# A change to a kernel

A Trainium2 kernel in raw Bass. Each change is traced through the code before it is run; then its result is given, and at the end why.

## The inputs

From the reference program:

~~~python
kernel_name = 'mk_adaln_d1_jaxref_r8_ac5a52'
~~~

The reference program's inputs, by name, type and shape:

~~~text
L0_attn_x: float32 [4, 1024, 128]
L0_attn_omega: float32 [64, 64]
L0_attn_wq: float32 [1024, 128]
L0_attn_wk: float32 [1024, 128]
L0_attn_wv: float32 [1024, 128]
L0_attn_wo: float32 [128, 1024]
L0_attn_bo: float32 [128]
L0_ffn_wg: float32 [128, 8]
L0_ffn_w1: float32 [8, 128, 512]
L0_ffn_b1: float32 [8, 512]
L0_ffn_w2: float32 [8, 512, 128]
L0_ffn_b2: float32 [8, 128]
L0_c: float32 [4, 128]
L0_wmod: float32 [128, 768]
~~~

## The kernel

This version passes the check below. Parts that the changes do not touch are left out, as marked.

~~~python
from contextlib import ExitStack
import concourse.bass as bass
from concourse import mybir
F32 = mybir.dt.float32
F32R = mybir.dt.float32r
BF16 = mybir.dt.bfloat16
I32 = mybir.dt.int32
U32 = mybir.dt.uint32
ALU = mybir.AluOpType
ACT = mybir.ActivationFunctionType
AX = mybir.AxisListType.X
P = 128
def build(nc, x, omega, wq, wk, wv, wo, bo, wg, w1, b1, w2, b2, cond, wmod, out):
    B, S, D = x.shape
# ... lines 15 to 18 left out
    E, _, HID = w1.shape
    KH = HID // P
    N = B * S
    NCH = N // P
# ... lines 23 to 27 left out
    NG = NSL // GS
    RW = D + 3
# ... lines 30 to 37 left out
    with ExitStack() as ctx:
# ... lines 39 to 41 left out
        def sem(name):
            if name not in sems:
                sems[name] = ctx.enter_context(nc.semaphore(name))
            return sems[name]
# ... lines 46 to 49 left out
        x_sb = sb("x_sb", [P, NCH * D])
# ... lines 51 to 54 left out
        ident = sb("ident", [P, P])
# ... lines 56 to 65 left out
        b1_col = sb("b1_col", [P, E * KH])
# ... lines 67 to 80 left out
        psum = [ctx.enter_context(nc.psum_tensor(f"bank{i}", [P, 512], F32)) for i in range(8)]
# ... lines 82 to 90 left out
        def moments(dve, tag, src, st, mv, var, n):
# ... lines 92 to 95 left out
            dve.tensor_scalar(var[:], mv[:, 1:2], 1e-5, None, ALU.add).then_inc(sem(tag + "_var"), 1)
# ... lines 97 to 102 left out
        def first_norm(dve, n, par):
            dve.wait_ge(sem("hT_in"), times(n - 1))
            dve.wait_ge(sem("ln1_rstd"), n + 1)
            dve.tensor_scalar(xn[par][:], x_sb[:, bass.ds(n * D, D)], mv1[:, 0:1], rs1[:, 0:1],
                              ALU.subtract, ALU.mult).then_inc(sem("xn_ready"), 1)
        def by_pairs(w, half):
            return w[:].rearrange("p (z t m) -> p t z m", z=2, m=M)[:, half * 4:half * 4 + 4]
        def attention():
            with ExitStack() as tmp:
# ... lines 112 to 134 left out
                x2_now = tsb("x2_now", [P, D])
# ... lines 136 to 143 left out
                prob = tsb("prob", [P, E])
                total = tsb("total", [P, 1])
                both = tsb("both", [P, 1])
# ... lines 147 to 162 left out
                silu_b = tsb("silu_b", [P, B, P])
                wmod_sb = tsb("wmod_sb", [P, 6 * D])
                b1_nat = tsb("b1_nat", [E * KH, P])
# ... lines 166 to 172 stand in the diff
                    done = ("x_begun", "kv_loaded", "later_loads")[min(i, 2)]
                    eng.dma_start(x_sb[:, first * D:(first + n) * D].rearrange("p (c d) -> p c d", d=D),
                                  x_v[:, first:first + n, :]).then_inc(sem(done), 16)
# ... lines 176 to 189 left out
                def on_steps(eng, step):
                    for c in range(0, NCH + 2):
# ... lines 192 to 194 left out
                def live(c, ahead=0):
                    return not isinstance(c, int) or 0 <= c + ahead < NCH
                with nc.Block(no_gpsimd_drain=True) as block:
                    @block.tensor
                    def _(pe):
                        def project(kind, c, par):
# ... lines 201 to 206 left out
                            if isinstance(c, int) and c == -1:
                                pe.wait_ge(sem("wT_split"), SPLIT[w] + 2)
# ... lines 209 to 274 left out
                        def state_gain(g, c, par, j):
# ... lines 276 to 284 left out
                            else:
                                pe.wait_ge(sem("gain0_out"), c + 1)
                                if live(c, 2):
                                    pe.wait_ge(sem("hT_out"), c + 3)
# ... lines 289 to 297 left out
                        def attended_T(half, c):
# ... lines 299 to 303 left out
                            for j in range(4):
                                t = half * 4 + j
                                mm = pe.transpose(psum[BANK[kind]][:, j * P:(j + 1) * P],
                                                  att[:, 2 * t:2 * t + 2, :].rearrange("p a b -> p (a b)"), ident[:])
                            mm.then_inc(sem(kind + "_in"), 1)
                        def small():
                            pe.wait_ge(sem("silu_ready"), 1)
                            pe.transpose(psum[7][:, 0:B], c_silu[:], ident[0:B, 0:B]).then_inc(sem("small_filled"), 1)
# ... lines 312 to 314 left out
                            pe.matmul(psum[7][:, 64:64 + B], wmod_sb[:, D:2 * D], siluT[:], start=True, stop=True).then_inc(sem("mod_filled"), 1)
                            pe.wait_ge(sem("s_om"), 32)
                            pe.transpose(psum[6][:, 0:P], om_blk[:], ident[:]).then_inc(sem("small_filled"), 1)
# ... lines 318 to 327 stand in the diff
                            mm.then_inc(sem("mod_filled"), 1)
                        def weights(n):
                            k, half = WEIGHTS[n]
                            if n >= 4:
                                pe.wait_ge(sem("wT_split"), n - 3)
                            src = w_nat[k[-1]]
                            for j in range(4):
                                t = half * 4 + j
                                o = weight_bank(n)[:, j * P:(j + 1) * P]
                                if k in "qkv":
                                    mm = pe.transpose(o, src[:, t, :], ident[:])
                                else:
                                    mm = pe.matmul(o, src[:, t, :], omT_blk[:], start=True, stop=True)
                            mm.then_inc(sem("wT_filled"), 1)
                        def closing_weights():
                            pe.wait_ge(sem("wo_loaded"), 32)
                            for half in range(2):
                                for j in range(4):
# ... lines 346 to 353 stand in the diff
                            else:
                                pe.wait_ge(sem("hT_out"), n)
                            pe.wait_ge(sem("xn_ready"), n + 1)
                            pe.transpose(psum[7][:, 0:P], xn[n][:], ident[:]).then_inc(sem("hT_in"), 1)
                        def opening():
                            pe.wait_ge(sem("ident_ready"), 2)
                            for i in range(16):
                                pe.transpose(psum[7][:, 0:P], ident[:], ident[:])
                            pe.wait_ge(sem("wq_loaded"), 16)
                            weights(0)
                            weights(1)
                            small()
                            first_T(0)
# ... lines 367 to 372 stand in the diff
                            pe.wait_ge(sem("kv_loaded"), 48)
# ... lines 374 to 396 stand in the diff
                        def routing_T(c, par):
                            if c <= NCH:
                                pe.wait_ge(sem("o2_out"), c)
                            pe.wait_ge(sem("h2_ready"), c - 1)
                            pe.transpose(psum[BANK["h2T"]][:, 0:P], h2_cur[par][:, 0:D], ident[:]).then_inc(sem("h2T_in"), 1)
# ... lines 402 to 404 left out
                        def routing_rank(c):
                            o = psum[BANK["rank"]]
                            if c < NCH:
# ... lines 408 to 411 left out
                        def add_heads(c):
                            pe.wait_ge(sem("attT0_out"), c)
                            pe.wait_ge(sem("attT1_out"), c)
                            if c < NCH:
# ... lines 416 to 419 left out
                        def closing_steps():
                            c, par = NCH, NCH % 2
                            attend_state(1, c - 1, 1 - par, CPB - 1)
                            keep_busy(6)
                            attend(1, c - 1, 1 - par, CPB - 1)
                            keep_busy(12)
                            attended_T(0, c)
                            attended_T(1, c)
                            keep_busy(4)
                            add_heads(c)
                            routing_T(c, par)
# ... lines 431 to 437 stand in the diff
                            keep_busy(8)
                            routing_rank(c)
                            keep_busy(48)
                        def step(c, b, j):
                            if isinstance(c, int) and c >= NCH:
                                if c == NCH:
# ... lines 444 to 448 left out
                            last = live(c, -2)
                            if front:
# ... lines 451 to 458 stand in the diff
                                project("k0", c, nxt)
                                project("k1", c, nxt)
# ... lines 461 to 472 left out
                            if last:
# ... lines 474 to 477 left out
                            if last:
                                routing_logits(c)
                            if live(c, 2):
                                pe.wait_ge(sem("gain0_out"), c + 1)
                                pe.wait_ge(sem("xn_ready"), c + 3)
                                pe.transpose(psum[BANK["hT"]][:, 0:P], xn[par][:], ident[:]).then_inc(sem("hT_in"), 1)
# ... lines 484 to 486 left out
                            if c == 0:
                                pe.wait_ge(sem("woT_ready"), 2)
# ... lines 489 to 502 left out
                    def _(act):
                        def squares(k, c):
                            act.wait_ge(sem(f"norm_{k}_ready"), c + 1)
                            for half in range(2):
                                act.wait_ge(sem(f"{k}{half}_in"), c + 2)
                                act.activation(square[k][:, half * 512:(half + 1) * 512], psum[half][:],
                                               ACT.Square).then_inc(sem(f"{k}{half}_out"), 1)
                        def exps(k, c, nxt):
                            act.wait_ge(sem(f"p{k}0_out"), c + 2)
                            act.wait_ge(sem(f"p{k}1_out"), c + 2)
                            if k == "q":
                                act.wait_ge(sem("tq1_in"), times(c))
                            else:
                                act.wait_ge(sem("gain1_in"), times(c))
                            act.activation(phi[k][nxt][:], expo[k][:], ACT.Exp).then_inc(sem(f"phi_{k}_ready"), 1)
                        def shift_scale(c, b, j, par):
# ... lines 519 to 523 left out
                            act.activation(h_hi[par][:], rows, ACT.Identity, bias=sa_col[:, own],
                                           scale=ca_col[:, own]).then_inc(sem("hT_out"), 1)
# ... lines 526 to 530 left out
                        def weight_hi(n):
                            k, half = WEIGHTS[n]
                            act.wait_ge(sem("wT_filled"), n + 1)
                            act.copy(by_pairs(wT_hi[k], half), weight_bank(n)[:].rearrange("p (t z m) -> p t z m", z=2, m=M)).then_inc(sem("wT_hi_done"), 1)
                        def modulation_out(m):
                            act.wait_ge(sem("mod_filled"), m + 2)
                            if MODS[m] is cb_b:
                                act.activation(MODS[m][:, 0:B * D], psum[MOD_BANK[m]][:], ACT.Copy, bias=1.0).then_inc(sem("mod_used"), 1)
                            else:
                                act.copy(MODS[m][:, 0:B * D], psum[MOD_BANK[m]][:]).then_inc(sem("mod_used"), 1)
                        def opening():
# ... lines 542 to 548 left out
                            weight_hi(0)
                            weight_hi(1)
                            act.wait_ge(sem("small_used"), 2)
# ... lines 552 to 576 stand in the diff
                            front, back, tail = live(c, 1), live(c), live(c, -1)
                            def features_T_out(k, half):
                                act.wait_ge(sem(f"t{k}{half}_in"), c + 1)
# ... lines 580 to 586 left out
                            last = live(c, -2)
                            if front:
                                squares("q", c)
# ... lines 590 to 592 left out
                            if front:
                                squares("k", c)
# ... lines 595 to 612 left out
                            if last:
                                act.wait_ge(sem("choose_step"), 4 * (c - 1) - 1)
                                act.wait_ge(sem("weight_step"), times(4 * (c - 2)))
                                act.activation(prob[:], below[:], ACT.Exp, accum_out=total[:]).then_inc(sem("prob_ready"), 1)
# ... lines 617 to 623 left out
                    def _(dve):
                        def sum_squares(k, c):
                            dve.wait_ge(sem(f"{k}1_out"), c + 2)
                            dve.tensor_reduce(norm[k][:], square[k][:].rearrange("p (h d) -> p h d", d=DH), AX,
                                              ALU.add).then_inc(sem(f"norm_{k}_ready"), 1)
# ... lines 629 to 637 left out
                        def weight_lo(n):
                            k, half = WEIGHTS[n]
                            dve.wait_ge(sem("wT_hi_done"), n + 1)
                            dve.tensor_tensor(by_pairs(wT_lo[k], half), weight_bank(n)[:].rearrange("p (t z m) -> p t z m", z=2, m=M),
                                              by_pairs(wT_hi[k], half).bitcast(F32), ALU.subtract).then_inc(sem("wT_split"), 1)
                        def condition(n):
                            if n == 0:
                                dve.wait_ge(sem("c_exp"), 1)
                                dve.tensor_scalar(c_sig[:], c_sig[:], 1.0, None, ALU.add).then_inc(sem("d_chain"), 1)
                                dve.wait_ge(sem("d_chain"), 1)
                                dve.reciprocal(c_sig[:], c_sig[:]).then_inc(sem("d_chain"), 1)
                                dve.wait_ge(sem("d_chain"), 2)
                                dve.tensor_tensor(c_silu[:], c_nat[:], c_sig[:], ALU.mult).then_inc(sem("silu_ready"), 1)
                                return
                            if n == 1:
                                dve.wait_ge(sem("small_filled"), 1)
                                dve.tensor_copy(siluT[:], psum[7][:, 0:B]).then_inc(sem("small_used"), 1)
                            if n == 2:
                                dve.wait_ge(sem("mod_filled"), 1)
                                dve.tensor_copy(sa_col[:, 0:B], psum[7][:, 0:B])
                                dve.tensor_scalar(ca_col[:, 0:B], psum[7][:, 64:64 + B], 1.0, None, ALU.add).then_inc(sem("small_used"), 1)
                                dve.wait_ge(sem("small_filled"), 2)
# ... lines 660 to 663 left out
                        def bound_gate(m):
                            t = (ga_b, gb_b)[m]
                            g = t[:, 0:B * D]
# ... lines 667 to 673 stand in the diff
                            dve.wait_ge(sem("d_chain"), 3 * m + 4)
                            dve.scalar_tensor_tensor(out=g, in0=mag[:], scalar=0.5, in1=sgn[:], op0=ALU.max, op1=ALU.mult).then_inc(sem("d_chain"), 1)
                            dve.wait_ge(sem("d_chain"), 3 * m + 5)
                        def opening():
# ... lines 678 to 685 left out
                            weight_lo(0)
                            first_norm(dve, 0, 0)
                            condition(2)
                            weight_lo(1)
# ... lines 690 to 704 stand in the diff
                            exponent("q", 0, -1)
                            exponent("q", 1, -1)
                            exponent("k", 0, -1)
                            exponent("k", 1, -1)
                            first_norm(dve, 2, 0)
                        def step(c, b, j):
# ... lines 711 to 713 left out
                            def mask(z):
                                dve.wait_ge(sem(f"a{z}_in"), c + 1)
                                dve.tensor_tensor(scores[:].rearrange("p (g y i) t -> p y g (i t)", g=2, y=2)[:, z],
                                                  psum[BANK[f"a{z}"]][:].rearrange("p (g x) -> p g x", g=2),
                                                  within[:].rearrange("p i t -> p (i t)").unsqueeze(1).to_broadcast([P, 2, 4 * HALF]),
                                                  ALU.mult).then_inc(sem(f"a{z}_out"), 1)
                            def normalise(g, c):
                                for z in range(2):
                                    o = psum[BANK[f"o{z}"]][:, 0:4 * VW].rearrange("p (h w) -> p h w", w=VW)
                                    dve.wait_ge(sem(f"o{2 * g + z}_in"), c + 1)
                                    dve.tensor_scalar(den[g][:, z, :].unsqueeze(2), o[:, :, DH:VW], 1e-6, None, ALU.add)\
                                       .then_inc(sem("den_step"), 1)
                                dve.wait_ge(sem("den_step"), 6 * c + 3 * g + 2)
                                dve.reciprocal(rden[g][:], den[g][:]).then_inc(sem("den_step"), 1)
# ... lines 728 to 734 left out
                            def state_add(g):
# ... lines 736 to 740 left out
                                if j == 0:
                                    dve.tensor_scalar(mid[:, pairs, :], early, FEATURE_SCALE, None, ALU.mult).then_inc(done, 1)
                                else:
                                    dve.scalar_tensor_tensor(out=mid[:, pairs, :], in0=early, scalar=FEATURE_SCALE,
                                                             in1=state[par][:, pairs, :], op0=ALU.mult, op1=ALU.add).then_inc(done, 1)
# ... lines 746 to 750 left out
                            def choose():
# ... lines 752 to 762 left out
                                dve.tensor_scalar(hot[:, E:2 * E], iota_e[:], best_f[:, 1:2], -1.0, ALU.is_equal, ALU.mult)\
                                   .then_inc(sem("hot_ready"), 1)
                            def find_places():
                                n = c - 1
                                dve.wait_ge(sem("rank_in"), n)
                                dve.tensor_tensor(place[:], psum[BANK["rank"]][:, 0:2 * E], taken[:], ALU.add).then_inc(sem("slot_step"), 1)
                                dve.tensor_tensor(taken[:], psum[BANK["rank"]][:, 2 * E:4 * E], taken[:], ALU.add).then_inc(sem("rank_out"), 1)
                            def find_slots():
# ... lines 771 to 775 left out
                                dve.scalar_tensor_tensor(out=place[:], in0=over[:], scalar=float(SKIP), in1=place[:],
                                                         op0=ALU.mult, op1=ALU.add).then_inc(sem("slot_step"), 1)
                                dve.wait_ge(sem("slot_step"), 5 * n - 2)
                                dve.tensor_tensor(place[:], place[:], hot[:], ALU.mult).then_inc(sem("slot_step"), 1)
                                dve.wait_ge(sem("slot_step"), 5 * n - 1)
# ... lines 781 to 786 stand in the diff
                                dve.wait_ge(sem("norm2_step"), 3 * (c - 1))
                                dve.tensor_tensor(upd[1][:], upd[0][:], ga_b[:, own], ALU.mult).then_inc(sem("norm2_step"), 1)
                                dve.wait_ge(sem("norm2_step"), 3 * c - 2)
                                dve.tensor_tensor(x2_now[:], x_sb[:, n * D:c * D], upd[1][:], ALU.add).then_inc(sem("x2_ready"), 1)
                                dve.wait_ge(sem("x2_ready"), c)
                                moments(dve, "ln2", x2_now[:], st2, mv2, var2, c)
                                choose()
                                dve.wait_ge(sem("ln2_rstd"), c)
                                dve.tensor_scalar(xn2[:], x2_now[:], mv2[:, 0:1], rs2[:, 0:1], ALU.subtract, ALU.mult).then_inc(sem("norm2_step"), 1)
                                dve.wait_ge(sem("norm2_step"), 3 * c - 1)
                                dve.tensor_tensor(xm2[:], xn2[:], cb_b[:, own], ALU.mult).then_inc(sem("norm2_step"), 1)
# ... lines 798 to 800 left out
                                dve.tensor_tensor(h2_cur[nxt][:, 0:D], xm2[:], sb_b[:, own], ALU.add).then_inc(sem("h2_ready"), 1)
                                find_places()
                                find_slots()
                            last = live(c, -2)
# ... lines 805 to 825 left out
                            if last and c != NCH:
                                choose()
                            if back:
# ... lines 829 to 834 stand in the diff
                                exponent("k", 1, c)
                            if back:
                                normalise(0, c)
                            if tail:
                                dve.wait_ge(sem("x2_ready"), times(c - 1))
                                dve.wait_ge(sem("wo_in"), c)
                                dve.tensor_tensor(upd[0][:], psum[BANK["wo"]][:, 0:D], bo_b[:], ALU.add).then_inc(sem("wo_out"), 1)
                            if last and c != NCH:
                                find_slots()
                            if c == NCH:
                                last_norm(c)
                            elif c == NCH + 1:
                                dve.wait_ge(sem("w1_in0"), 16)
                                dve.tensor_copy(w1_hi[0], w1_nat[0][:]).then_inc(sem("w1_hi_done"), 1)
                                dve.wait_ge(sem("w1_hi_done"), 1)
                                dve.tensor_tensor(w1_lo[0], w1_nat[0][:], w1_hi[0].bitcast(F32), ALU.subtract).then_inc(sem("w1_split"), 1)
                            elif tail:
                                dve.wait_ge(sem("x2_ready"), c)
                                moments(dve, "ln2", x2_now[:], st2, mv2, var2, c)
# ... lines 854 to 856 left out
                    def _(pool):
                        def low(n):
                            pool.wait_ge(sem("hT_out"), n + 1)
                            pool.tensor_tensor(h_lo[n % 2][:], twice(h_full)[:, 0:P + HALF], twice(h_hi[n % 2])[:, 0:P + HALF].bitcast(F32), ALU.subtract).then_inc(sem("h_split"), 1)
                        def opening():
                            pool.memset(om_blk[:], 0.0).then_inc(sem("ident_ready"), 1)
                            pool.memset(ident[:], 0.0).then_inc(sem("p_chain"), 1)
                            pool.memset(causal[:], 1.0).then_inc(sem("p_chain"), 1)
                            pool.wait_ge(sem("p_chain"), 2)
                            pool.affine_select(out=ident[:], in_=ident[:], compare_op=ALU.not_equal, fill=1.0, base=0,
# ... lines 867 to 901 left out
                        def step(c, b, j):
                            par = j % 2
                            nxt = 1 - par
                            last = live(c, -2)
                            def find_weights():
                                n = c - 1
                                pool.wait_ge(sem("prob_ready"), n)
                                pool.tensor_tensor(both[:], prob[:, 0:1], prob[:, 1:2], ALU.add)
                                pool.tensor_scalar(total[:], total[:], 1e-9, None, ALU.mult).then_inc(sem("weight_step"), 1)
                                pool.wait_ge(sem("weight_step"), 4 * n - 3)
                                pool.tensor_scalar(both[:], both[:], total[:, 0:1], None, ALU.max).then_inc(sem("weight_step"), 1)
                                pool.wait_ge(sem("weight_step"), 4 * n - 2)
                                pool.tensor_tensor(both[:], both[:], inverse[:], ALU.pow).then_inc(sem("weight_step"), 1)
                                pool.wait_ge(sem("weight_step"), 4 * n - 1)
                                pool.tensor_scalar(h2_cur[par][:, D + 1:D + 3], prob[:, 0:2], both[:, 0:1], None, ALU.mult).then_inc(sem("weight_step"), 1)
                            def scatter():
                                pool.wait_ge(sem("weight_step"), 4 * (c - 1))
                                pool.wait_ge(sem("slot_ready"), c - 1)
                                for k in range(2):
                                    pool.indirect_dma_start(
                                        out=dispatched[:, :], in_=h2_cur[par][:], in_offset=None,
                                        out_offset=bass.IndirectOffsetOnAxis(ap=slot[par][:, k:k + 1].bitcast(U32), axis=0),
                                        bounds_check=2 * E * CAP - 1, oob_is_err=False).then_inc(sem(f"sent{par}"), 16)
                            if isinstance(c, int) and c == NCH:
                                pool.wait_ge(sem(f"sent{nxt}"), 32 * ((c - 1) >> 1))
                                pool.tensor_copy(h2_cur[nxt][:, D:D + 1], token[:, c - 1:c])
                                rstd(pool, "ln2", var2, rs2, c)
                                find_weights()
                                scatter()
                                pool.wait_ge(sem("x2_ready"), c)
                                pool.tensor_copy(x_sb[:, (c - 1) * D:c * D], x2_now[:])
                                return
                            if live(c, 3):
# ... lines 935 to 941 stand in the diff
                                own = bass.ds((b + (j - 1) // CPB) * D, D)
                                xs = x_sb[:, bass.ds(n * D, D)]
                                pool.wait_ge(sem("wo_out"), c)
                                pool.tensor_tensor(upd[1][:], upd[0][:], ga_b[:, own], ALU.mult).then_inc(sem("norm2_step"), 1)
                                pool.wait_ge(sem("norm2_step"), 3 * c - 2)
                                pool.tensor_tensor(x2_now[:], xs, upd[1][:], ALU.add).then_inc(sem("x2_ready"), 1)
                                rstd(pool, "ln2", var2, rs2, c)
                                pool.wait_ge(sem("x2_ready"), c)
                                pool.tensor_copy(xs, x2_now[:])
                                pool.wait_ge(sem("ln2_rstd"), c)
                                pool.tensor_scalar(xn2[:], x2_now[:], mv2[:, 0:1], rs2[:, 0:1], ALU.subtract, ALU.mult).then_inc(sem("norm2_step"), 1)
                                pool.wait_ge(sem("norm2_step"), 3 * c - 1)
                                pool.tensor_tensor(xm2[:], xn2[:], cb_b[:, own], ALU.mult).then_inc(sem("norm2_step"), 1)
# ... lines 955 to 957 left out
                                pool.tensor_copy(h2_cur[nxt][:, D:D + 1], token[:, bass.ds(n, 1)])
                                pool.tensor_tensor(h2_cur[nxt][:, 0:D], xm2[:], sb_b[:, own], ALU.add).then_inc(sem("h2_ready"), 1)
                            if last:
# ... lines 961 to 966 left out
                        for par in range(2):
                            pool.wait_ge(sem(f"sent{par}"), 16 * NCH)
                    @block.sync
                    def _(sp):
                        sp.dma_start(w_nat["q"][:], wq.rearrange("(j p) d -> p j d", p=P)).then_inc(sem("wq_loaded"), 16)
                        sp.wait_ge(sem("ident_ready"), 1)
                        for i in range(2):
                            sp.dma_start(om_blk[i * M:(i + 1) * M, i * DH:(i + 1) * DH], omega).then_inc(sem("s_om"), 16)
                        x_piece(sp, 1)
                        for k, w in (("k", wk), ("v", wv)):
                            sp.dma_start(w_nat[k][:], w.rearrange("(j p) d -> p j d", p=P)).then_inc(sem("kv_loaded"), 16)
                        sp.dma_start(wo_nat[:], wo).then_inc(sem("wo_loaded"), 16)
                        sp.dma_start(b1_nat[:], b1.rearrange("e (k p) -> (e k) p", p=P)).then_inc(sem("wo_loaded"), 16)
                        for i in range(2, len(X_PIECES)):
                            x_piece(sp, i)
                        sp.dma_start(b2_b[:], b2.rearrange("(a e) d -> a (e d)", a=1).to_broadcast([P, E * D])).then_inc(sem("later_loads"), 16)
                        sp.wait_ge(sem("blank_ready"), 1)
                        def two_at_most(n):
                            if n >= 2:
                                sp.wait_ge(sem(f"blanked{n % 2}"), n // 2 * 16)
# ... lines 987 to 992 left out
                        for e in range(2):
                            sp.dma_start(w1_nat[e][:], w1_rows[e * P:(e + 1) * P, :]).then_inc(sem(f"w1_in{e}"), 16)
                            sp.dma_start(w2_sb[e][:], w2_rows[:, e * KH:(e + 1) * KH, :]).then_inc(sem(f"w2_in{e}"), 16)
# ... lines 996 to 999 left out
        h2_cur = [sb(f"h2_cur{i}", [P, RW]) for i in range(2)]
# ... lines 1001 to 1003 left out
        def experts():
            with ExitStack() as tmp:
# ... lines 1006 to 1031 left out
                BY_PE = (3, 5, 7)
                def steps_before(i):
                    return 2 * i - sum(k < i for k in BY_PE)
                def first_rows(eng, k, part):
                    tiles = slice(part * FIRST, (part + 1) * FIRST)
                    eng.dma_start(region[k][0][:, tiles, :], slot_rows[:, k * NG, tiles, :])\
                       .then_inc(sem("region_in0" if part else "first_in"), 16)
# ... lines 1039 to 1046 left out
                with nc.Block(no_gpsimd_drain=True) as block:
                    @block.sync
                    def _(sp):
                        def step(g, j, w, e):
                            par = j % 2
                            sp.wait_ge(sem("rows_ready"), times(g - 1))
                            if isinstance(g, int) and g == 2:
                                sp.wait_ge(sem("ids_ready"), 1)
                            if isinstance(g, int) and g == 0:
# ... lines 1056 to 1061 stand in the diff
                            if j % GPE == 0 and at_least(e, 1) and exists(e + 1):
                                sp.wait_ge(sem("w1_split"), e)
                                sp.dma_start(w1_nat[1 - w][:], w1_rows[bass.ds((e + 1) * P, P), :]).then_inc(sem(f"w1_in{1 - w}"), 16)
                        on_groups(sp, step)
                        for par in range(2):
                            sp.wait_ge(sem(f"y_stored{par}"), NG // 2 * 16 * GS)
                        for i in range(NPASS):
                            sp.dma_start(y_got[0][i][:], y_v[:, 0, i * HC:(i + 1) * HC, :]).then_inc(sem(f"y_loaded{i}"), 16)
                        for i in range(NPASS):
                            sp.wait_ge(sem("out_ready"), i + 1)
                            sp.dma_start(out_v[:, i * HC:(i + 1) * HC, :], x_pass(i)).then_inc(sem("out_stored"), 16)
                        sp.wait_ge(sem("out_stored"), 16 * NPASS)
                    @block.gpsimd
                    def _(pool):
                        def scatter(g, par):
                            last = isinstance(g, int) and g == NG - 1
                            if not last:
                                pool.wait_ge(sem("y_out"), g + 1)
                            for t in range(GS):
                                if last:
# ... lines 1082 to 1090 left out
                    def _(pe):
                        def down(g, par, w):
# ... lines 1093 to 1095 left out
                            last = isinstance(g, int) and g == NG - 1
# ... lines 1097 to 1145 left out
                    def _(act):
                        for part in range(2):
                            first_rows(act, 1, part)
                        def step(g, j, w, e):
# ... lines 1150 to 1154 left out
                            for k in range(KH):
                                act.wait_ge(sem(f"hid{k}_in"), g + 1)
                                act.activation(hidden[par][:, k, :], psum[2 + k][:], ACT.Gelu,
                                               bias=b1_col[:, bass.ds(e * KH + k, 1)]).then_inc(sem(f"hid{k}_out"), 1)
                            if j % GPE == 1 and at_least(e, 1) and exists(e + 1):
                                act.wait_ge(sem("y_in"), g - 1)
                                act.dma_start(w2_sb[1 - w][:], w2_rows[:, bass.ds((e + 1) * KH, KH), :]).then_inc(sem(f"w2_in{1 - w}"), 16)
# ... lines 1162 to 1167 left out
                    def _(dve):
# ... lines 1169 to 1178 left out
                        def merge(g, j, par):
                            begun = 0
                            if isinstance(g, int) and g == 0:
                                begun = FIRST
                                dve.wait_ge(sem("first_in"), 32)
# ... lines 1184 to 1189 left out
                            def slot_weights():
                                of = second[:, bass.ds(g * GS, GS)]
                                dve.tensor_tensor(slot_weight[j][:], region[1][par][:, :, D + 2], of, ALU.mult).then_inc(sem("merge_step"), 1)
# ... lines 1193 to 1203 left out
                            dve.scalar_tensor_tensor(out=slot_id[j][:], in0=second[:, bass.ds(g * GS, GS)], scalar=float(N),
                                                     in1=rows[par][:, :, D], op0=ALU.mult, op1=ALU.add).then_inc(sem("ids_ready"), 1)
# ... lines 1206 to 1241 left out
                        for i in range(NPASS):
# ... lines 1243 to 1245 left out
                            if i in BY_PE:
                                dve.wait_ge(sem("pair_summed"), BY_PE.index(i) + 1)
                                both = psum[2 + BY_PE.index(i)][:].rearrange("p (c d) -> p c d", d=D)
                            else:
                                both = y0
                                dve.tensor_tensor(y0, y0, y1, ALU.add).then_inc(sem("combine_step"), 1)
                                dve.wait_ge(sem("combine_step"), steps_before(i) + 1)
                            dve.tensor_tensor(y0, both, gb_b[:, b * D:(b + 1) * D].unsqueeze(1).to_broadcast([P, HC, D]),
                                              ALU.mult).then_inc(sem("combine_step"), 1)
                            dve.wait_ge(sem("combine_step"), steps_before(i + 1))
                            dve.tensor_tensor(x_pass(i), x_pass(i), y0, ALU.add).then_inc(sem("out_ready"), 1)
# ... lines 1257 to 1278 left out
~~~

## The check

Each version is built for the chip and then run in the instruction-level simulator with its race detector on. The run must end, and the outputs must be finite and agree with the reference within bounds. A version can fail by a data race, a semaphore race, a deadlock, NaN or inf, wrong values, a read of memory that it has not written, or a refusal by the build. The simulator fills memory that was never written with NaN and refuses most reads of bytes that still belong to an earlier tile. The race detector takes semaphore waits and drains, with what follows from them, as order. Queue order serves between TensorE's matmuls and transposes, except in the row-tile case below; on another engine it does not order a compute instruction's write after an earlier compute instruction's read, whatever the distance. It also counts as data races, when nothing orders them, two engines on one PSUM bank and 32-partition quadrant, reads included; two matmuls from different row tiles of one tiling mode into one bank and quadrant; and two Pool instructions in which different Q7 cores both read or both write the same 16 partitions, the cores being counted from each operand's start partition. A wait on an engine's compute instruction covers its earlier compute instructions. Most reads of SBUF or PSUM bytes last written under another tensor's name are refused, padding included.

## Change 1, to the kernel above

~~~diff
--- before.py
+++ after.py
@@ -166,7 +166,7 @@
                 WEIGHTS = [(k, half) for k in ("q", "pq", "k", "v", "pk") for half in range(2)]
                 SPLIT = {k: 2 * i for i, k in enumerate(("q", "pq", "k", "v", "pk"))}
                 MODS = (ga_b, sb_b, cb_b, gb_b)
-                MOD_BANK = (6, 6, 2, 3)
+                MOD_BANK = (6, 6, 7, 6)
                 X_PIECES = ((0, 1), (1, 2), (3, 9), (12, 10), (22, 10))
                 def x_piece(eng, i):
                     first, n = X_PIECES[i]
@@ -318,10 +318,10 @@
                         def modulation(m):
                             if m == 0:
                                 pe.wait_ge(sem("small_used"), 4)
-                            elif m == 1:
-                                pe.wait_ge(sem("mod_used"), 1)
+                            elif m == 2:
+                                pe.wait_ge(sem("hT_out"), 2)
                             else:
-                                pe.wait_ge(sem("wT_split"), 7 + m)
+                                pe.wait_ge(sem("mod_used"), (m + 1) // 2)
                             for b in range(B):
                                 mm = pe.matmul(psum[MOD_BANK[m]][:, b * D:(b + 1) * D], silu_b[:, b, :],
                                                wmod_sb[:, (2 + m) * D:(3 + m) * D], start=True, stop=True)
@@ -346,8 +346,8 @@
                                     t = half * 4 + j
                                     mm = pe.transpose(psum[4 + half][:, j * P:(j + 1) * P], wo_nat[:, t * P:(t + 1) * P], ident[:])
                                 mm.then_inc(sem("woT_filled"), 1)
-                            pe.wait_ge(sem("mod_used"), 2)
-                            pe.transpose(psum[6][:, 0:E * KH], b1_nat[:], ident[0:E * KH, 0:E * KH]).then_inc(sem("small_filled"), 1)
+                            pe.wait_ge(sem("woT_ready"), 1)
+                            pe.transpose(psum[4][:, 0:E * KH], b1_nat[:], ident[0:E * KH, 0:E * KH]).then_inc(sem("small_filled"), 1)
                         def first_T(n):
                             if n == 0:
                                 pe.wait_ge(sem("small_used"), 2)
@@ -367,6 +367,7 @@
                             pe.wait_ge(sem("small_used"), 3)
                             weights(2)
                             weights(3)
+                            modulation(0)
                             pe.wait_ge(sem("h_split"), 1)
                             project("q0", -1, 0)
                             project("q1", -1, 0)
@@ -374,23 +375,22 @@
                             weights(4)
                             weights(5)
                             weights(6)
+                            weights(7)
+                            modulation(1)
                             project("k0", -1, 0)
                             project("k1", -1, 0)
-                            weights(7)
                             project("v0", -1, 0)
                             project("v1", -1, 0)
                             weights(8)
                             weights(9)
-                            modulation(0)
                             first_T(1)
                             project("pq0", -1, 0)
                             project("pq1", -1, 0)
-                            modulation(1)
+                            closing_weights()
                             project("pk0", -1, 0)
                             project("pk1", -1, 0)
                             modulation(2)
                             modulation(3)
-                            closing_weights()
                         def keep_busy(n):
                             for i in range(n):
                                 pe.transpose(psum[0][:, 0:P], ident[:], ident[:])
@@ -431,7 +431,7 @@
                             routing_logits(c)
                             routing_rank(c)
                             c, par = NCH + 1, 1 - par
-                            keep_busy(24)
+                            keep_busy(3)
                             routing_T(c, par)
                             keep_busy(2)
                             routing_logits(c)
@@ -451,8 +451,6 @@
                                 pe.wait_ge(sem("h_split"), c + 2)
                                 project("q0", c, nxt)
                                 project("q1", c, nxt)
-                            if c == 0:
-                                pe.wait_ge(sem("mod_used"), 4)
                             features_T("tq0", c, par)
                             features_T("tk0", c, par)
                             if front:
@@ -552,25 +550,25 @@
                             shift_scale(-2, -1, CPB - 2, 0)
                             weight_hi(2)
                             weight_hi(3)
-                            squares("q", -1)
+                            modulation_out(0)
                             weight_hi(4)
                             weight_hi(5)
+                            squares("q", -1)
                             weight_hi(6)
+                            weight_hi(7)
+                            modulation_out(1)
                             squares("k", -1)
-                            weight_hi(7)
                             values(-1, 0)
                             weight_hi(8)
                             weight_hi(9)
-                            modulation_out(0)
                             shift_scale(-1, -1, CPB - 1, 1)
                             exps("q", -1, 0)
-                            exps("k", -1, 0)
-                            modulation_out(1)
-                            modulation_out(2)
-                            modulation_out(3)
                             for half in range(2):
                                 act.wait_ge(sem("woT_filled"), half + 1)
                                 act.copy(woT[:, half * 4:half * 4 + 4, :].rearrange("p j d -> p (j d)"), psum[4 + half][:]).then_inc(sem("woT_ready"), 1)
+                            exps("k", -1, 0)
+                            modulation_out(2)
+                            modulation_out(3)
                         def step(c, b, j):
                             par = j % 2
                             nxt = 1 - par
@@ -667,7 +665,7 @@
                             dve.wait_ge(sem("mod_used"), 4)
                             if m == 0:
                                 dve.wait_ge(sem("small_filled"), 3)
-                                dve.tensor_copy(b1_col[:], psum[6][:, 0:E * KH])
+                                dve.tensor_copy(b1_col[:], psum[4][:, 0:E * KH])
                             dve.tensor_scalar(sgn[:], g, 0.0, -0.5, ALU.is_ge, ALU.add).then_inc(sem("d_chain"), 1)
                             dve.wait_ge(sem("d_chain"), 3 * m + 3)
                             dve.scalar_tensor_tensor(out=mag[:], in0=g, scalar=4.0, in1=sgn[:], op0=ALU.mult, op1=ALU.mult).then_inc(sem("d_chain"), 1)
@@ -690,15 +688,14 @@
                             condition(3)
                             weight_lo(2)
                             weight_lo(3)
-                            dve.wait_ge(sem("kv_loaded"), 48)
+                            weight_lo(4)
+                            weight_lo(5)
                             first_moments(dve, 1)
                             sum_squares("q", -1)
                             first_norm(dve, 1, 1)
-                            weight_lo(4)
-                            weight_lo(5)
                             weight_lo(6)
+                            weight_lo(7)
                             sum_squares("k", -1)
-                            weight_lo(7)
                             weight_lo(8)
                             weight_lo(9)
                             first_moments(dve, 2)
@@ -781,6 +778,17 @@
                                 dve.tensor_reduce(slot_f[:], place[:].rearrange("p (k e) -> p k e", e=E), AX, ALU.add).then_inc(sem("slot_step"), 1)
                                 dve.wait_ge(sem("slot_step"), 5 * n)
                                 dve.tensor_tensor(slot[par][:], slot_f[:], sign[:], ALU.mult).then_inc(sem("slot_ready"), 1)
+                            def last_weights():
+                                n = c - 1
+                                dve.wait_ge(sem("prob_ready"), n)
+                                dve.tensor_tensor(both[:], prob[:, 0:1], prob[:, 1:2], ALU.add)
+                                dve.tensor_scalar(total[:], total[:], 1e-9, None, ALU.mult).then_inc(sem("weight_step"), 1)
+                                dve.wait_ge(sem("weight_step"), 4 * n - 3)
+                                dve.tensor_scalar(both[:], both[:], total[:, 0:1], None, ALU.max).then_inc(sem("weight_step"), 1)
+                                dve.wait_ge(sem("weight_step"), 4 * n - 2)
+                                dve.reciprocal(both[:], both[:]).then_inc(sem("weight_step"), 1)
+                                dve.wait_ge(sem("weight_step"), 4 * n - 1)
+                                dve.tensor_scalar(h2_cur[par][:, D + 1:D + 3], prob[:, 0:2], both[:, 0:1], None, ALU.mult).then_inc(sem("weight_step"), 1)
                             def last_norm(c):
                                 n, own = c - 1, slice((B - 1) * D, B * D)
                                 dve.wait_ge(sem("wo_out"), c)
@@ -829,6 +837,8 @@
                                 state_add(1)
                             if front:
                                 exponent("k", 0, c)
+                            if c == NCH + 1:
+                                last_weights()
                             if last and c != NCH:
                                 find_places()
                             if front:
@@ -935,7 +945,7 @@
                                 rstd(pool, "ln1", var1, rs1, c + 4)
                             if live(c, 2):
                                 low(c + 2)
-                            if last:
+                            if last and c < NCH:
                                 find_weights()
                             if live(c, -1):
                                 n = c - 1
@@ -1056,6 +1066,8 @@
                                 for part in range(2):
                                     first_rows(sp, 0, part)
                                 return
+                            if g == 1:
+                                sp.wait_ge(sem("first_in"), 32)
                             for k in range(2):
                                 sp.dma_start(region[k][par][:], slot_rows[:, g + k * NG, :, :])\
                                   .then_inc(sem(f"region_in{par}"), 16)
~~~

### Trace

1. Hunks in diff order.
 - MOD_BANK: (6,6,2,3) becomes (6,6,7,6).
 - `modulation`: m=2 waits `hT_out` 2; m=1 and m=3 wait `mod_used` (m+1)//2.
 - `closing_weights`: the b1 transpose moves from bank 6 to bank 4, behind `woT_ready` 1.
 - PE opening: `modulation(0)`, `weights(7)`, `modulation(1)` and `closing_weights()` move earlier.
 - `keep_busy(24)` becomes 3 (bank 0 only).
 - PE step 0 loses its wait `mod_used` 4.
 - ACT opening: order follows the PE's, except that `weight_hi` 4 and 5 now stand before `squares("q", -1)`.
 - DVE `bound_gate`: b1 is read from bank 4.
 - DVE opening: wait `kv_loaded` 48 removed; `weight_lo` 4, 5, 7 move earlier.
 - DVE: new `last_weights`, called at c == NCH+1.
 - Pool: `find_weights` only for c < NCH in the ordinary step.
 - Experts, SP: at g == 1, wait `first_in` 32.

2. Bank 6 in the opening. The om transpose writes bank 6. `modulation(0)` waits `small_used` 4, which needs the DVE past `condition(2)`; the fourth increment is in left-out lines, and `condition(3)` stands before `weight_lo(2)`. `small` gives `mod_filled` 1, so m=0..3 give 2..5 and `modulation_out(m)` waits m+2, matching. m=1 waits (1+1)//2 = 1: output 0 is read. m=3 waits (3+1)//2 = 2: output 1 is read. Bank 6 has four fills and each follows the previous read.

3. Bank 7 for m=2. Its last earlier contents are the hT transposes of chunks 0 and 1. `shift_scale(-1, -1, CPB - 1, 1)` ends in `.then_inc(sem("hT_out"), 1)`, the second increment. A wait on an ACT compute instruction covers earlier ACT compute instructions, and `first_T` uses the same signal to reuse bank 7. `modulation(2)` is thus ordered after the last hT read.

4. Removed wait `mod_used` 4 in step 0: who protects banks 6 and 7 while ACT runs `modulation_out(2)` and `(3)`? The old wait stood just before `features_T("tq0")`. BANK is left out. Banks 2 and 3 were the old banks for m=2 and 3, and nothing in the new code leaves modulation data there. Weights 8 and 9 used them: the old m=2 wait of `wT_split` 9 on bank 2 and m=3 wait of 10 on bank 3 fit a four-bank rotation 2..5, and `project("pk0")` waits SPLIT 8+2 = 10.
 After the two feature transposes comes `project("k0", c, nxt)`. `squares` reads `psum[half]` for q and k alike, so k0 shares bank 0 with q0 and should follow the ACT square of q at c=0 (that wait is in left-out lines). That square comes after `modulation_out(3)` on ACT. Later writes, the gain and the hT transpose at `gain0_out` 1 included, therefore follow both reads. What remains is tq0 and tk0 themselves in bank 6 or 7. The old code had b1 sitting in bank 6 with a later DVE read there which `mod_used` 4 did not cover, so bank 6 is unlikely; bank 7 serves hT in the opening, and whether tq0 or tk0 use it is left out. No printed line shows a conflict.

5. `closing_weights` between pq and pk, into banks 4 and 5. Weights 6 and 7 used these; `project("v0")` waits SPLIT["v"]+2 = 8, so weights 0..7 are split and both readers are finished. Could pq lie in 4 or 5? In the old order closing followed pk with no wait on the exponents, so pk cannot be there; pq's bank is left out, and the `psum[half]` pattern points to 0 and 1. b1 then goes to bank 4 behind `woT_ready` 1, the ACT copy of `psum[4]`. That write is ordered.

6. The DVE read of b1 in bank 4 waits `small_filled` 3: siluT 1, om 2, b1 3. Correct. Against the next PE write of bank 4 in step 0, the place of `bound_gate` and the bank table are left out. This stays open.

7. Deadlock walk through the opening.
 - PE: weights 2, 3, modulation 0, wait `h_split` 1, q, weights 4..7 (splits 1..4), modulation 1, k (split 6), v (split 8), weights 8, 9 (splits 5, 6), first_T(1), pq, closing, pk (split 10), modulations 2, 3.
 - ACT: hi 2, 3, out 0, hi 4, 5, squares q, hi 6, 7, out 1, squares k, values, hi 8, 9, shift_scale, exps q, woT copies, exps k, outs 2, 3.
 - DVE: lo 2..5, moments 1, sum q, norm 1, lo 6, 7, sum k, lo 8, 9, moments 2, exponents.
 Out 1 needs modulation 1, which needs out 0: fine. k needs lo5, which needs hi5, ahead of squares q: fine. v needs lo7, which needs hi7; between stand moments 1, sum q, norm 1 and lo6; sum q is served by q and norm 1 by Pool's second rstd. Closing waits `woT_ready` 1, which needs exps q, which needs the q exponents, issued after pq is on the PE: fine. exps k follows woT half 1, filled before the PE wait.
 One new edge: moments 1 now follow lo4 and lo5, hence PE weights 4, which stand after `h_split` 1. Should the Pool opening put its second rstd before `low(0)`, a cycle would close; that order is left out. Doing low(0) first is the natural start, as chunk 1 arrives later.

8. Removed `kv_loaded` 48: chunk 1 of x arrives under that name (X_PIECES[1] covers chunks 1 and 2). PE waits 48 before `weights(4)`; that gives `wT_filled` 5, `weight_hi(4)`, then `weight_lo(4)`, which waits `wT_hi_done` 5. `first_moments(dve, 1)` comes after it, so the load is ordered.

9. `last_weights`, n = NCH. Pool does n = 1..NCH-1, the last of these in its c == NCH branch. ACT's `prob` waits `weight_step` times(4*(NCH-1)), so when `prob_ready` reaches NCH all Pool increments have landed; DVE's 4n-3 to 4n come from DVE alone. No semaphore race.
 - `both`, `total`: Pool's last accesses precede that same `prob_ready`.
 - Between dependent DVE instructions each wait is present; the first sum into `both` precedes the instruction whose increment is awaited. The Trainium skill says the DRAIN alone would not make such a read safe.
 - `h2_cur[par]` columns D+1, D+2: the older scatter read that buffer. Pool at c = NCH waits `sent{nxt}` before its `find_weights`; `nxt` there is `par` at NCH+1. The chain through `weight_step` and `prob_ready` carries this to DVE.
 - The new scatter waits `weight_step` 4*NCH, which only DVE's last increment meets. Pool has no other `find_weights` there, so the total is right.
 - `reciprocal` for `pow` with `inverse`: same value if `inverse` holds -1, as its name says; operands are [P,1] fp32 in SBUF, legal on DVE.
 `choose()` precedes `last_weights` on DVE, so ACT can raise `prob_ready`: no cycle.

10. `c < NCH`: `on_steps` runs `range(0, NCH + 2)`, plain ints. `g == 1` wait: `first_in` gets 16 from SP at g=0 and 16 from ACT's start, total 32; neither waits on SP's g=1. The shorter `keep_busy` only removes repeated bank 0 writes.

11. Weighing. No printed line gives a fault; counts, banks and order close. The riskiest new access is `modulation(2)` into bank 7, closed before it by `pe.wait_ge(sem("hT_out"), 2)` and after it by the k projection behind ACT's step-0 squares. Left open by unprinted lines are b1 in bank 4 against step 0's first writer there (a race), and the Pool opening order (a hang). The forecast is a pass.

Verdict before the run: it passes the check (chance of passing: 73 in 100).

### Result

The version failed with a data race.

~~~text
RaceCondition: Single-core race (core 0)
READ(x_sb) without proper synchronization with prior op WRITE(x_sb) which is Pool instruction #560, but this READ is only synchronized with Pool instructions through #557.
Prior Instruction I-13668 :  PL TensorCopy wait:S[x2_ready]>=32 out=[dt.float32@x_sb_set+3968:[[4096, 128], [1, 128]]] in=[dt.float32@x2_now_set:[[128, 128], [1, 128]]] 
Current Instruction I-15616 : DVE TensorTensor wait:S[combine_step]>=13 out=[dt.float32@x_sb_set+3584:[[4096, 128], [1, 512]]] in=[dt.float32@x_sb_set+3584:[[4096, 128], [1, 512]], dt.float32@y_got0_7_set:[[512, 128], [1, 512]]] op=AluOpType.add  update:S[out_ready]++1
~~~

## Trying a fix

The prior write, Pool #560 with `x2_ready` >= 32, is `pool.tensor_copy(x_sb[:, (c - 1) * D:c * D], x2_now[:])` at c = NCH = 32: offset 3968 is 31 * 128. The read, with `combine_step` >= 13, is the last pass's add into `x_pass(i)`, columns 3584 to 4095. The copy increments nothing. Formerly Pool's `find_weights` at NCH + 1 followed it, and the `scatter` wait for `weight_step` 4 * NCH counted those later Pool instructions, hence covered the copy. `if last and c < NCH:` moved that work to the DVE, so Pool's closing `sent` waits now cover only DMAs. The copy needs its own increment, awaited by Pool before the block ends; that place also protects `x2_now`, which the copy reads and whose space is released.

~~~diff
--- before.py
+++ after.py
@@ -940,5 +940,5 @@
                                 scatter()
                                 pool.wait_ge(sem("x2_ready"), c)
-                                pool.tensor_copy(x_sb[:, (c - 1) * D:c * D], x2_now[:])
+                                pool.tensor_copy(x_sb[:, (c - 1) * D:c * D], x2_now[:]).then_inc(sem("last_x_kept"), 1)
                                 return
                             if live(c, 3):
@@ -977,4 +977,5 @@
                         for par in range(2):
                             pool.wait_ge(sem(f"sent{par}"), 16 * NCH)
+                        pool.wait_ge(sem("last_x_kept"), 1)
                     @block.sync
                     def _(sp):
~~~

The copy runs once, so the new semaphore reaches 1 and Pool's wait cannot hang. The end of the block already carries Pool's `sent` waits to the experts, so it should carry this one to the DVE. The cost is one more semaphore. The failing read belongs to the last output pass, so most other accesses had been checked; hidden risks are the last pass and the output values, `reciprocal` in place of `pow` included. A pass is likely. Chance of passing: 92 in 100.

The patched version passed the check.

The run confirms the missing completion order and the repair; the patched version was not run on a chip. Pool's closing wait cures the fault and gives up only Pool's freedom to leave the block before the copy completes. The cause takes `scatter` at NCH + 1 as certain, but its call stands in left-out lines; the printed self-waits of `find_weights` covered the copy anyway. The `x2_now` protection was not tested alone.

## Why change 1 failed

The check takes semaphore waits and drains as order, and a wait on an engine's compute instruction covers its earlier compute instructions. Before the change, the first `weight_step` wait inside `find_weights`, for 4 * n - 3, already covered the copy. The Trainium skill's GPSIMD page likewise ties completion to the instruction's semaphore. Chip harm is unclear: the order was missing, but most of the expert phase lies between.

The trace in hindsight. Step 9 missed the lost order, though its counts hold. It quoted the wait `weight_step` 4*NCH and noted "which only DVE's last increment meets", but judged only whether the count was right. It did not ask what Pool's own increments had ordered until then.

Step 10 treated `c < NCH` as a question of loop types and passed over the waits that go with the removed call.

The c == NCH branch was printed, its closing `tensor_copy` without a `then_inc` included, and so were the combine loop's reads of `x_pass(i)`.

Step 11's "No printed line gives a fault" and "counts, banks and order close" were therefore false. Its two open places, b1 in bank 4 and the Pool opening order, were not reported by either run, and the patched version keeps both.

To carry over. When a producer's work moves to another engine, list what every wait on the old engine's increments, its self-waits included, also covered. An earlier instruction there without its own increment, such as a final copy inside a block with `no_gpsimd_drain=True`, may lose its only completion order.
